# Filler matmuls on TensorE between the layer-2 result products and the per-chunk transposes in the third block

A Trainium2 kernel in raw Bass, reviewed for correctness before it was run.

## The reference

~~~python
import numpy as np
import jax
import jax.numpy as jnp
def _softmax(x, axis=-1):
    return jax.nn.softmax(x, axis=axis)
def _gelu(x):
    return jax.nn.gelu(x, approximate=True)
def _silu(x):
    return jax.nn.silu(x)
def _sigmoid(x):
    return jax.nn.sigmoid(x)
def _layernorm(x, axis=-1, eps=1e-05):
    m = jnp.mean(x, axis=axis, keepdims=True)
    v = jnp.var(x, axis=axis, keepdims=True)
    return (x - m) / jnp.sqrt(v + eps)
def _scatter_add(tgt, idx, src, axis=0):
    return tgt.at[idx].add(src)
def _segment_sum(src, seg, n):
    return jax.ops.segment_sum(src, seg, n)
kernel_name = 'mk_gnn_resnorm_d4_gnn_r8_b9cd20'
def setup_inputs(seed: int=0):
    np.random.seed(seed)
    _w = jnp.asarray
    def _rec_inputs():
        import jax
        import jax.numpy as jnp
        _gk = jax.random.key(seed)
        x = -0.0001006 + 1 * jax.random.normal(jax.random.fold_in(_gk, 1), (6250, 96), jnp.float32)
        _s = jax.random.randint(jax.random.fold_in(_gk, 2), (50000,), 0, 6250, jnp.int32)
        _d = jax.random.randint(jax.random.fold_in(_gk, 3), (50000,), 0, 6250, jnp.int32)
        _loop = jnp.arange(6250, dtype=jnp.int32)
        src = jnp.concatenate([_s, _d, _loop])
        dst = jnp.concatenate([_d, _s, _loop])
        _o = jnp.argsort(dst, stable=True)
        src = src[_o]
        dst = dst[_o]
        edge_attr_4 = 0.000714719 + 1.00021 * jax.random.normal(jax.random.fold_in(_gk, 12), (106250, 4), jnp.float32)
        edge_weight = jax.random.uniform(jax.random.fold_in(_gk, 14), (106250,), jnp.float32, 0.0, 1)
        return (x, src, dst, edge_attr_4, edge_weight)
    x, src, dst, edge_attr_4, edge_weight = _rec_inputs()
    def _L0_gnn_setup():
        import jax, jax.numpy as jnp
        import numpy as np
        N_NODES = 6250
        N_EDGES = 100000
        IN_DIM = 96
        HID = 96
        def _gcn_conv(x, src, dst, norm, W, b, n_nodes):
            xw = x @ W
            msg = xw[src] * norm[:, None]
            agg = jax.ops.segment_sum(msg, dst, num_segments=n_nodes)
            return agg + b
        key = jax.random.key(seed)
        k1, k2, k3, k4 = jax.random.split(key, 4)
        x = jax.random.normal(k1, (N_NODES, IN_DIM), dtype=jnp.float32)
        edge_index = jax.random.randint(k2, (2, N_EDGES), 0, N_NODES, dtype=jnp.int64)
        s1 = 1.0 / np.sqrt(IN_DIM)
        s2 = 1.0 / np.sqrt(HID)
        W1 = jax.random.normal(k3, (IN_DIM, HID), dtype=jnp.float32) * s1
        b1 = jnp.zeros((HID,), dtype=jnp.float32)
        W2 = jax.random.normal(k4, (HID, HID), dtype=jnp.float32) * s2
        b2 = jnp.zeros((HID,), dtype=jnp.float32)
        return {'x': x, 'edge_index': edge_index, 'W1': W1, 'b1': b1, 'W2': W2, 'b2': b2}
    _L0_gnn_all = _L0_gnn_setup()
    _L0_gnn_in = {k: v for k, v in _L0_gnn_all.items() if k in ('W1', 'b1', 'W2', 'b2')}
    del _L0_gnn_all
    def _L1_gnn_setup():
        import jax, jax.numpy as jnp
        import numpy as np
        N = 6250
        E = 100000
        D = 96
        def _mean_aggr(h, src, dst, num_nodes):
            msgs = h[src]
            summed = jax.ops.segment_sum(msgs, dst, num_segments=num_nodes)
            deg = jax.ops.segment_sum(jnp.ones((src.shape[0],), h.dtype), dst, num_segments=num_nodes)
            return summed / jnp.maximum(deg, 1.0)[:, None]
        def _sage_conv(h, src, dst, Wl, bl, Wr, num_nodes):
            agg = _mean_aggr(h, src, dst, num_nodes)
            return agg @ Wl.T + bl + h @ Wr.T
        key = jax.random.key(seed)
        ks = jax.random.split(key, 8)
        s = 1.0 / np.sqrt(D)
        return {'x': jax.random.normal(ks[0], (N, D), dtype=jnp.float32), 'edge_index': jax.random.randint(ks[1], (2, E), 0, N, dtype=jnp.int64), 'Wl1': jax.random.normal(ks[2], (D, D), dtype=jnp.float32) * s, 'bl1': jnp.zeros((D,), dtype=jnp.float32), 'Wr1': jax.random.normal(ks[3], (D, D), dtype=jnp.float32) * s, 'Wl2': jax.random.normal(ks[4], (D, D), dtype=jnp.float32) * s, 'bl2': jnp.zeros((D,), dtype=jnp.float32), 'Wr2': jax.random.normal(ks[5], (D, D), dtype=jnp.float32) * s}
    _L1_gnn_all = _L1_gnn_setup()
    _L1_gnn_in = {k: v for k, v in _L1_gnn_all.items() if k in ('Wl1', 'bl1', 'Wr1', 'Wl2', 'bl2', 'Wr2')}
    del _L1_gnn_all
    def _L2_gnn_setup():
        import jax, jax.numpy as jnp
        import numpy as np
        N_NODES = 6250
        N_EDGES = 100000
        D_FEAT = 96
        D_OUT = 96
        key = jax.random.key(seed)
        ks = jax.random.split(key, 6)
        feat = jax.random.normal(ks[0], (N_NODES, D_FEAT), dtype=jnp.float32)
        affine = jax.random.uniform(ks[1], (N_EDGES,), dtype=jnp.float32)
        mlp_w = jax.random.normal(ks[2], (D_OUT, 2 * D_FEAT), dtype=jnp.float32) * (1.0 / np.sqrt(2 * D_FEAT))
        mlp_b = jax.random.normal(ks[3], (D_OUT,), dtype=jnp.float32) * 0.01
        src_idx = jax.random.randint(ks[4], (N_EDGES,), 0, N_NODES, dtype=jnp.int64)
        dst_idx = jax.random.randint(ks[5], (N_EDGES,), 0, N_NODES, dtype=jnp.int64)
        return {'feat': feat, 'affine': affine, 'mlp_w': mlp_w, 'mlp_b': mlp_b, 'src_idx': src_idx, 'dst_idx': dst_idx}
    _L2_gnn_all = _L2_gnn_setup()
    _L2_gnn_in = {k: v for k, v in _L2_gnn_all.items() if k in ('mlp_w', 'mlp_b')}
    del _L2_gnn_all
    def _L3_gnn_setup():
        import jax, jax.numpy as jnp
        import numpy as np
        EPS = 1e-05
        def _mlp(h, W, b, gamma, beta):
            h = jax.nn.relu(h @ W + b)
            mu = jnp.mean(h, axis=0)
            var = jnp.mean(jnp.square(h - mu), axis=0)
            return gamma * (h - mu) * jax.lax.rsqrt(var + EPS) + beta
        key = jax.random.key(seed)
        ks = jax.random.split(key, 10)
        N, E, C_in, C_out, E_dim = (6250, 100000, 96, 96, 4)
        x = jax.random.normal(ks[0], (N, C_in), dtype=jnp.float32)
        edge_index = jax.random.randint(ks[1], (2, E), 0, N, dtype=jnp.int64)
        edge_attr = jax.random.normal(ks[2], (E, E_dim), dtype=jnp.float32)
        s = lambda fan_in: 1.0 / np.sqrt(fan_in)
        W_node = jax.random.uniform(ks[3], (C_in, C_out), jnp.float32, -s(C_in), s(C_in))
        b_node = jnp.zeros((C_out,), jnp.float32)
        g_node = jnp.ones((C_out,), jnp.float32)
        beta_node = jnp.zeros((C_out,), jnp.float32)
        W_edge = jax.random.uniform(ks[4], (E_dim, C_out), jnp.float32, -s(E_dim), s(E_dim))
        b_edge = jnp.zeros((C_out,), jnp.float32)
        g_edge = jnp.ones((C_out,), jnp.float32)
        beta_edge = jnp.zeros((C_out,), jnp.float32)
        M_in = 2 * C_in + C_out
        W_msg = jax.random.uniform(ks[5], (M_in, C_out), jnp.float32, -s(M_in), s(M_in))
        b_msg = jnp.zeros((C_out,), jnp.float32)
        g_msg = jnp.ones((C_out,), jnp.float32)
        beta_msg = jnp.zeros((C_out,), jnp.float32)
        return dict(x=x, edge_index=edge_index, edge_attr=edge_attr, W_node=W_node, b_node=b_node, g_node=g_node, beta_node=beta_node, W_edge=W_edge, b_edge=b_edge, g_edge=g_edge, beta_edge=beta_edge, W_msg=W_msg, b_msg=b_msg, g_msg=g_msg, beta_msg=beta_msg)
    _L3_gnn_all = _L3_gnn_setup()
    _L3_gnn_in = {k: v for k, v in _L3_gnn_all.items() if k in ('W_node', 'b_node', 'g_node', 'beta_node', 'W_edge', 'b_edge', 'g_edge', 'beta_edge', 'W_msg', 'b_msg', 'g_msg', 'beta_msg')}
    del _L3_gnn_all
    return {'x': x, 'src': src, 'dst': dst, 'edge_attr_4': edge_attr_4, 'edge_weight': edge_weight, 'L0_gnn_W1': _L0_gnn_in['W1'], 'L0_gnn_b1': _L0_gnn_in['b1'], 'L0_gnn_W2': _L0_gnn_in['W2'], 'L0_gnn_b2': _L0_gnn_in['b2'], 'L1_gnn_Wl1': _L1_gnn_in['Wl1'], 'L1_gnn_bl1': _L1_gnn_in['bl1'], 'L1_gnn_Wr1': _L1_gnn_in['Wr1'], 'L1_gnn_Wl2': _L1_gnn_in['Wl2'], 'L1_gnn_bl2': _L1_gnn_in['bl2'], 'L1_gnn_Wr2': _L1_gnn_in['Wr2'], 'L2_gnn_mlp_w': _L2_gnn_in['mlp_w'], 'L2_gnn_mlp_b': _L2_gnn_in['mlp_b'], 'L3_gnn_W_node': _L3_gnn_in['W_node'], 'L3_gnn_b_node': _L3_gnn_in['b_node'], 'L3_gnn_g_node': _L3_gnn_in['g_node'], 'L3_gnn_beta_node': _L3_gnn_in['beta_node'], 'L3_gnn_W_edge': _L3_gnn_in['W_edge'], 'L3_gnn_b_edge': _L3_gnn_in['b_edge'], 'L3_gnn_g_edge': _L3_gnn_in['g_edge'], 'L3_gnn_beta_edge': _L3_gnn_in['beta_edge'], 'L3_gnn_W_msg': _L3_gnn_in['W_msg'], 'L3_gnn_b_msg': _L3_gnn_in['b_msg'], 'L3_gnn_g_msg': _L3_gnn_in['g_msg'], 'L3_gnn_beta_msg': _L3_gnn_in['beta_msg']}
def reference(x, src, dst, edge_attr_4, edge_weight, L0_gnn_W1, L0_gnn_b1, L0_gnn_W2, L0_gnn_b2, L1_gnn_Wl1, L1_gnn_bl1, L1_gnn_Wr1, L1_gnn_Wl2, L1_gnn_bl2, L1_gnn_Wr2, L2_gnn_mlp_w, L2_gnn_mlp_b, L3_gnn_W_node, L3_gnn_b_node, L3_gnn_g_node, L3_gnn_beta_node, L3_gnn_W_edge, L3_gnn_b_edge, L3_gnn_g_edge, L3_gnn_beta_edge, L3_gnn_W_msg, L3_gnn_b_msg, L3_gnn_g_msg, L3_gnn_beta_msg):
    import jax
    import jax.numpy as jnp
    def _L0_gnn_ref(x, edge_index, W1, b1, W2, b2):
        import jax, jax.numpy as jnp
        import numpy as np
        N_NODES = 6250
        N_EDGES = 100000
        IN_DIM = 96
        HID = 96
        def _gcn_conv(x, src, dst, norm, W, b, n_nodes):
            xw = x @ W
            msg = xw[src] * norm[:, None]
            agg = jax.ops.segment_sum(msg, dst, num_segments=n_nodes)
            return agg + b
        n_nodes = x.shape[0]
        loops = jnp.arange(n_nodes, dtype=edge_index.dtype)
        src = jnp.concatenate([edge_index[0], loops])
        dst = jnp.concatenate([edge_index[1], loops])
        deg = jax.ops.segment_sum(jnp.ones(dst.shape, dtype=x.dtype), dst, num_segments=n_nodes)
        dinv = jnp.where(deg > 0, jax.lax.rsqrt(deg), 0.0)
        norm = dinv[src] * dinv[dst]
        h = jax.nn.relu(_gcn_conv(x, src, dst, norm, W1, b1, n_nodes))
        h = jax.nn.relu(_gcn_conv(h, src, dst, norm, W2, b2, n_nodes))
        return h
    def _L1_gnn_ref(x, edge_index, Wl1, bl1, Wr1, Wl2, bl2, Wr2):
        import jax, jax.numpy as jnp
        import numpy as np
        N = 6250
        E = 100000
        D = 96
        def _mean_aggr(h, src, dst, num_nodes):
            msgs = h[src]
            summed = jax.ops.segment_sum(msgs, dst, num_segments=num_nodes)
            deg = jax.ops.segment_sum(jnp.ones((src.shape[0],), h.dtype), dst, num_segments=num_nodes)
            return summed / jnp.maximum(deg, 1.0)[:, None]
        def _sage_conv(h, src, dst, Wl, bl, Wr, num_nodes):
            agg = _mean_aggr(h, src, dst, num_nodes)
            return agg @ Wl.T + bl + h @ Wr.T
        src, dst = (edge_index[0], edge_index[1])
        n = x.shape[0]
        h = _sage_conv(x, src, dst, Wl1, bl1, Wr1, n)
        h = jax.nn.relu(h)
        h = _sage_conv(h, src, dst, Wl2, bl2, Wr2, n)
        return h
    def _L2_gnn_ref(feat, affine, mlp_w, mlp_b, src_idx, dst_idx):
        import jax, jax.numpy as jnp
        import numpy as np
        N_NODES = 6250
        N_EDGES = 100000
        D_FEAT = 96
        D_OUT = 96
        msgs = feat[src_idx] * affine[:, None]
        agg = jax.ops.segment_sum(msgs, dst_idx, num_segments=feat.shape[0])
        gcn_feat = jnp.concatenate([feat, agg], axis=-1)
        out = gcn_feat @ mlp_w.T + mlp_b
        return out
    def _L3_gnn_ref(x, edge_index, edge_attr, W_node, b_node, g_node, beta_node, W_edge, b_edge, g_edge, beta_edge, W_msg, b_msg, g_msg, beta_msg):
        import jax, jax.numpy as jnp
        import numpy as np
        EPS = 1e-05
        def _mlp(h, W, b, gamma, beta):
            h = jax.nn.relu(h @ W + b)
            mu = jnp.mean(h, axis=0)
            var = jnp.mean(jnp.square(h - mu), axis=0)
            return gamma * (h - mu) * jax.lax.rsqrt(var + EPS) + beta
        node_feat = _mlp(x, W_node, b_node, g_node, beta_node)
        edge_feat = _mlp(edge_attr, W_edge, b_edge, g_edge, beta_edge)
        row, col = (edge_index[0], edge_index[1])
        message = jnp.concatenate([x[row], x[col], edge_feat], axis=1)
        message = _mlp(message, W_msg, b_msg, g_msg, beta_msg)
        agg = jax.ops.segment_sum(message, col, num_segments=node_feat.shape[0])
        return agg + node_feat
    edge_index = jnp.stack([src, dst])
    x = _layernorm(x + _L0_gnn_ref(x, edge_index, L0_gnn_W1, L0_gnn_b1, L0_gnn_W2, L0_gnn_b2), axis=-1)
    x = _layernorm(x + _L1_gnn_ref(x, edge_index, L1_gnn_Wl1, L1_gnn_bl1, L1_gnn_Wr1, L1_gnn_Wl2, L1_gnn_bl2, L1_gnn_Wr2), axis=-1)
    x = _layernorm(x + _L2_gnn_ref(x, edge_weight, L2_gnn_mlp_w, L2_gnn_mlp_b, src, dst), axis=-1)
    x = _layernorm(x + _L3_gnn_ref(x, edge_index, edge_attr_4, L3_gnn_W_node, L3_gnn_b_node, L3_gnn_g_node, L3_gnn_beta_node, L3_gnn_W_edge, L3_gnn_b_edge, L3_gnn_g_edge, L3_gnn_beta_edge, L3_gnn_W_msg, L3_gnn_b_msg, L3_gnn_g_msg, L3_gnn_beta_msg), axis=-1)
    return x
_drawn_inputs = setup_inputs
def setup_inputs(seed=0):
    import zlib
    import numpy as np
    out = dict(_drawn_inputs(seed))
    spreads = {'L0_gnn_b1': (0.0, 0.1),
     'L0_gnn_b2': (0.0, 0.1),
     'L1_gnn_bl1': (0.0, 0.1),
     'L1_gnn_bl2': (0.0, 0.1),
     'L3_gnn_b_node': (0.0, 0.309),
     'L3_gnn_g_node': (1.0, 0.6),
     'L3_gnn_beta_node': (0.0, 0.632),
     'L3_gnn_b_edge': (0.0, 0.1),
     'L3_gnn_g_edge': (1.0, 0.2),
     'L3_gnn_beta_edge': (0.0, 0.271),
     'L3_gnn_b_msg': (0.0, 0.1),
     'L3_gnn_g_msg': (1.0, 0.2),
     'L3_gnn_beta_msg': (0.0, 0.1)}
    factors = {'L2_gnn_mlp_b': 31.099}
    for name, (base, spread) in spreads.items():
        noise = np.random.default_rng([zlib.crc32(name.encode()), seed]).standard_normal(out[name].shape)
        drawn = base * np.exp(spread * noise) if base else spread * noise
        out[name] = jnp.asarray(drawn.astype(out[name].dtype))
    for name, factor in factors.items():
        out[name] = (out[name] * factor).astype(out[name].dtype)
    return out
~~~

## The kernel before

This version passed the check below.

Parts that the change does not touch are left out, as marked.

~~~python
import concourse.bass as bass
from concourse import mybir
from contextlib import ExitStack
def build(nc, x, pairs, weight_rows, edges, tails, mats_dram, rows_dram, bias_rows, cols, w_edge, out, N, E, F, FE):
    mats = list(mats_dram)
    fp32, bf16, fp16, i32 = mybir.dt.float32, mybir.dt.bfloat16, mybir.dt.float16, mybir.dt.int32
    ALU, ACT, AX = mybir.AluOpType, mybir.ActivationFunctionType, mybir.AxisListType
    P, U = 128, 8
    GE = P * U
    NG = -(-E // GE)
    NG += -NG % 4
    NT = NG * U
    FT, RT = E // P, E % P
    NPAD_E = NG * GE - E
    NB = -(-N // P)
    CB = 7
    assert NB % CB == 0 and F % 32 == 0 and F < P and RT
    NCH = NB // CB
    CW = CB * P
    NP = NB * P
    AW = NP + P
    MAXK = -(-N // P) + 1
    WIN, WIN_MUL, WIN_SHIFT = 80, 205, 14
    assert all((x * WIN_MUL >> WIN_SHIFT) >= x // WIN for x in range(N + P)) and (WIN - 1) * WIN_MUL >> WIN_SHIFT == 0
    MAXW = ((N + P) * WIN_MUL >> WIN_SHIFT) + 1
    EPS = 1e-5
    FAR = 1.0e6
    MISS = 4096.0
    WN, VW = 5, 25
    NV, NVT = 10, N // (10 * WN)
    BW = VW * WN
    KW = NB * WN
    KWE = KW + KW % 2
    EV = -(-VW // 4)
    assert N == NV * NVT * WN and NVT <= P and BW <= P and 2 * KW <= 512 and VW % 4 == 1 and E > P
    NBLK, GFIRST = 39, 80
    NODE0 = NBLK * BW
    NGATH = NG - GFIRST
    NTILE = NBLK * VW
    GT = GFIRST * U
    assert NODE0 <= N and NGATH > 0
    WBLK, WFIRST = 22, 44
    PAIRS, PB, PT = WBLK // 2, 2 * BW, 2 * VW
    NODEW, NTW, NWG = WBLK * BW, WBLK * VW, NG - WFIRST
    NVW = -(-NTW // NVT)
    assert WBLK % 2 == 0 and PB * 4 <= 1024 and 4 * NVT <= 512 and NVW == 5 and NODEW <= NODE0 and WFIRST <= GFIRST
    ctx = ExitStack()
    with ctx:
        def sb(name, shape, dt=fp32):
            return ctx.enter_context(nc.sbuf_tensor(name, shape, dt))
        def pb(name, shape, dt=fp32):
            return ctx.enter_context(nc.psum_tensor(name, shape, dt))
        def sem(name):
            return ctx.enter_context(nc.semaphore(name))
        table = nc.dram_tensor("table", (NP, F), fp32, kind="Internal").ap()
        qtable = nc.dram_tensor("qtable", (AW, 3 * F), bf16, kind="Internal").ap()
        degrow = nc.dram_tensor("degrow", (NB, P), fp32, kind="Internal").ap()
        UH, PARTS = U // 2, 6
        KE = PARTS * UH * FE
        UF4 = UH * FE
        ECH = P // UF4
        EGC = NG // ECH
        EPIECE = ((0, EGC - EGC // 2), (EGC - EGC // 2, EGC // 2))
        ECOLS, E_PARTS = EGC * 2 * P, (0, 1, 2, 0, 1, 0)
        assert P % UF4 == 0 and NG % ECH == 0 and len(E_PARTS) == PARTS and ECOLS == NT * FE
        eaT_dram = nc.dram_tensor("eaT_dram", (ECH, KE, ECOLS), bf16, kind="Internal").ap()
        keys_dram = nc.dram_tensor("keys_dram", (P, NTW), fp32, kind="Internal").ap()
        slos_dram = nc.dram_tensor("slos_dram", (P, NTW), fp16, kind="Internal").ap()
        blocks_dram = nc.dram_tensor("blocks_dram", (NBLK, P, NB * P), bf16, kind="Internal").ap()
        parts_dram = nc.dram_tensor("parts_dram", (NP, 3 * F), bf16, kind="Internal").ap()
        idx_all = sb("idx_all", [P, NG, U], i32)
        dstrel = sb("dstrel", [P, NG, U])
        X = sb("X", [P, NB, F])
        TAB = sb("TAB", [P, NB, F])
# ... lines 75 to 78 left out
        RB = spare[:, 0:NB * F].rearrange("p (b f) -> p b f", f=F)
        ea_all = spare[:, 0:ECOLS]
        M = sb("M", [F + 1, len(mats), F])
# ... lines 82 to 122 left out
        ARENA = 82272 // 4
# ... lines 124 to 137 left out
        EA_END = NG * 2 * KE * 2
# ... lines 139 to 143 left out
        KEYS = 6
# ... lines 145 to 170 left out
        third = Carve(0, 4 * ARENA)
        wadj = third(NB * PB).rearrange("p (b n) -> p b n", n=PB)
        assert third.at >= EA_END
        ew_all = third(NT).rearrange("p (g u) -> p g u", u=U)
# ... lines 175 to 190 left out
        WKEYS = 7
# ... lines 192 to 200 left out
        R = [tail[:, t_at:t_at + F], R1]
# ... lines 202 to 209 left out
        ps6 = ps67[:, 0:4, :].rearrange("p b n -> p (b n)")
        ps7 = ps67[:, 4:8, :].rearrange("p b n -> p (b n)")
        psA = [ps01, ps23]
        def mat(name):
# ... lines 214 to 236 left out
        FULL_H, LAST_T = FT // UH, FT % UH
        assert FULL_H + 1 == NG * 2 and 0 < LAST_T < UH
        EA_LOADS, EA_STORES = ECH + 2, ECH * PARTS
        NW = NV * NVT
# ... lines 241 to 258 left out
        BIAS_ROW = {"L0W1": "L0b1", "L0W2": "L0b2", "L2WaT": "L2b"}
# ... lines 260 to 264 left out
        HV = NV // 2
# ... lines 266 to 280 left out
        with nc.Block() as block:
            @block.vector
            def _(eng):
                N_DVE = 92
# ... lines 285 to 410 left out
            def _(eng):
# ... lines 412 to 430 left out
                CU = UH * FE
# ... lines 432 to 486 left out
            def _(eng):
# ... lines 488 to 491 left out
                eng.wait_ge(s_dve, step["spread"])
                nc.tensor.matmul(ps23[:, 0, 0:NG], spread_in[0:NG, 0, :], ident[0:NG, 0:NG], start=True, stop=True)
                nc.tensor.matmul(ps23[:, 4, 0:NG], spread_in[0:NG, 1, :], ident[0:NG, 0:NG], start=True, stop=True).then_inc(s_pe, 1)
                eng.wait_ge(s_bias, 16 * len(bias_rows))
                eng.wait_ge(s_mask, 4)
                nc.tensor.matmul(flat(ps45[:, 0:4, :])[:, 0:5 * F], ones_row[0:1, :], brow[0:1, 0:5, :].rearrange("a b f -> a (b f)"),
                                 start=True, stop=True).then_inc(s_pe, 1)
                for h in range(2):
                    for i, (name, source) in enumerate((("rel", run_c), ("src", run_d))):
# ... lines 501 to 511 left out
                eng.wait_ge(s_dve, step["ok"])
                nc.tensor.matmul(ok_ps, ones_row[0:1, :], ok, start=True, stop=True).then_inc(s_pe, 1)
            @block.scalar
            def _(eng):
# ... lines 516 to 567 left out
        ROUNDS = 5
        l_rows = [sem(f"l_rows{r}") for r in range(1, ROUNDS)]
        LAYER = {1: "L0W1", 2: "L0W2", 3: "L1Wl1T", 4: "L1Wl2T"}
        NODE_W = {3: "L1Wr1T", 4: "L1Wr2T"}
        NU = NBLK + NGATH
        spots = [3.0 + k * (NBLK - 4.4) / (NGATH - 1) for k in range(NGATH)]
        order = sorted([(i + 1.0, 0, i) for i in range(NBLK)] + [(spots[k], 1, k) for k in range(NGATH)])
        UNITS = [(kind == 0, i) for _, kind, i in order]
        SPOT = [[p for p, (is_block, i) in enumerate(UNITS) if is_block == want] for want in (False, True)]
# ... lines 577 to 584 left out
        STRAY, RB_FIRST, RB_STEP = 4, 7, 2
        EARLY = NODE0 - P
        NEARLY = EARLY // CW
        EARLY_AT = {SPOT[1][-(-(c + 1) * CW // BW) - 1] + 3 + (c == 0) * 8: c for c in range(NEARLY)}
        PAIRED = range(2, ROUNDS - 1)
        assert UNITS[0][0] and UNITS[1][0] and UNITS[NU - 2][0] and UNITS[NU - 1][0] and max(EARLY_AT) == NU - 3
        assert max(EARLY_AT) < NU - 1 and min(EARLY_AT) >= RB_FIRST + RB_STEP * (NCH - 1) + 2 and len(EARLY_AT) == NEARLY
        STRAY_GATHER = sum(p <= STRAY + 1 for p in SPOT[0]) - 1
        PRE, AHEAD = 7, 6
        HOTS_AT = {}
# ... lines 595 to 600 left out
        PROW = U * 3 * F // 2
        gat_rows = [work_all[:, i * PROW:(i + 1) * PROW].bitcast(bf16).rearrange("p (u c) -> p u c", c=3 * F) for i in range(3)]
        l_rel = small[:, U:U + 1]
        l_ps = [ps6[0:F + 1, P:2 * P], ps7[0:F + 1, P:2 * P]]
        hot = work_all[:, 0:NP // 2].bitcast(bf16)
        HALF = -(-4 * CW // WN)
        row_ps = [ps01, ps23, ps45]
        degT_ps = ps45[:, 4, 0:NB]
        apply_ps = [flat(ps45[:, 0:4, :])[:, 0:3 * F], flat(ps45[:, 4:8, :])[:, 0:3 * F]]
        place_ps = [ps6[0:F + 1, 0:P], ps7[0:F + 1, 0:P]]
        turn_ps = ps67
        s1, v1 = [small[:, 16 + 8 * i:16 + 8 * i + CB] for i in range(2)], [small[:, 32 + 8 * i:32 + 8 * i + CB] for i in range(2)]
# ... lines 613 to 624 left out
        with nc.Block() as block:
# ... lines 626 to 680 left out
            def _(eng):
                S = strays(eng)
# ... lines 683 to 857 left out
            def _(eng):
                S = strays(eng)
# ... lines 860 to 1085 left out
            def _(eng):
                S = strays(eng)
                def build_block(t):
# ... lines 1089 to 1093 left out
                    nc.tensor.matmul(both[:, :, (v % 2) * WN:(v % 2 + 1) * WN], srchot[(t // 4) % 3][:, t % 4, :],
                                     keyhot[t % KEYS][:, 0:KW].rearrange("p (b d) -> p b d", d=WN), start=True, stop=True).then_inc(built, 1)
                def count(c):
                    eng.wait_ge(hot_up, 1 if c < 4 else 2)
                    if c >= 3:
                        eng.wait_ge(deg_rows, c - 2)
                    for h in range(2):
                        last = nc.tensor.matmul(flat(row_ps[c % 3][0:F + 1, 4 * h:4 * h + 4, :])[:, 0:CW // 2], ones_bf[:, :],
                                                hot[:, c * CW + h * CW // 2:c * CW + (h + 1) * CW // 2], start=True, stop=True)
                    last.then_inc(counted, 1)
                def place(n):
# ... lines 1105 to 1109 left out
                def stray_products(r, n_next):
                    with eng.Fori(0, S) as i:
# ... lines 1112 to 1116 left out
                        if r == 0:
                            last = nc.tensor.matmul(l_ps[n_next % 2], l_rows_sb[:, 0:F + 1], l_oh, start=True, stop=True)
                        for part in range(3 if r else 0):
                            last = nc.tensor.matmul(l_ps[n_next % 2][0:F, :], l_rows_sb[:, part * F:(part + 1) * F], l_oh,
# ... lines 1121 to 1147 left out
                def node_product(r, c):
# ... lines 1149 to 1152 left out
                    for j in range(CB):
                        last = nc.tensor.matmul(ps23[:, j, 0:F], xT[0:F, j * P:(j + 1) * P], mat(NODE_W[r]), start=True, stop=True)
                    last.then_inc(rb_mm, 1)
                def product(r, c):
# ... lines 1157 to 1163 left out
                    for j in range(CB):
                        b = c * CB + j
                        out_ps = psA[c % 2][:, j, 0:F]
                        if r < 3:
                            last = nc.tensor.matmul(out_ps, aggX[:, b * P:(b + 1) * P], M[:, mats.index(LAYER[r]), :], start=True, stop=True)
                        else:
                            last = nc.tensor.matmul(out_ps, aggT[:, b * P:(b + 1) * P], mat(LAYER[r]), start=True, stop=True)
                    last.then_inc(prod, 1)
                def block_in(m):
# ... lines 1173 to 1281 left out
        NROW = 6
        summed, acc_done, added = sem("summed"), sem("acc_done"), sem("added")
        gathered = [sem(f"gathered{i}") for i in range(4)] + got[0:2]
        GOT = [0] * 4 + [(ROUNDS - 1) * NGATH // 3 * (16 * U)] * 2
# ... lines 1286 to 1289 left out
        W_GATHERED = [GOT[r] + -(-(NWG - r) // NROW) * (16 * U) for r in range(NROW)]
        M_GATHERED = [-(-(NG - r) // NROW) * (16 * U) for r in range(NROW)]
# ... lines 1292 to 1301 left out
        NODE_TILES = 3
        NODE_UNITS = -(-NB // NODE_TILES)
        node_xT = [work[2][0:F + 1, i * NODE_TILES * P:(i + 1) * NODE_TILES * P] for i in range(2)]
        node_T_ps = ps7[0:F, 0:NODE_TILES * P]
        node_ps = ps7[:, 0:NODE_TILES * F].rearrange("p (b f) -> p b f", f=F)
        newT = [work[0], work[2]]
        p_T, p_xT, p_pmm, p_p, p_tab = sem("p_T"), sem("p_xT"), sem("p_pmm"), sem("p_p"), sem("p_tab")
# ... lines 1309 to 1315 left out
        def dense_ps(m):
            bank = ((m + 1) * (PT // 2) + 3) % 4
            return flat((ps01, ps23)[bank // 2][0:F, bank % 2 * 4:bank % 2 * 4 + 4, :])[:, 0:PB]
        STEPS = PT + NB
        TOTAL = PAIRS * STEPS
        GROUP_AT = {(2 * k + 1) * TOTAL // (2 * NWG): k for k in range(NWG)}
        EDGE_AT = {(2 * e + 1) * TOTAL // (2 * NG): e for e in range(NG)}
        SUM_AT = {s + 4: k for s, k in GROUP_AT.items()}
        ADD_AT = {(m + 1) * STEPS: m for m in range(PAIRS - 1)}
        NODE_AT = {8 + (TOTAL - 40) * i // NODE_UNITS: i for i in range(NODE_UNITS)}
        NODE_LAG = 4
# ... lines 1327 to 1333 left out
        LN_FIRST, LN_SECOND = 2, 1
# ... lines 1335 to 1352 left out
        with nc.Block() as block:
            @block.gpsimd
            def _(eng):
                S = strays(eng)
# ... lines 1357 to 1389 left out
            def _(eng):
# ... lines 1391 to 1404 left out
                def evacuate(q):
                    eng.wait_ge(built, BUILT0 + 2 * q + 2)
                    m, j = divmod(q, PT // 2)
                    if m and j == 0:
                        eng.wait_ge(wapplied, m)
                    nc.scalar.activation(wadj[:, :, 2 * j * WN:2 * (j + 1) * WN], build_ps[q % 4], ACT.Copy).then_inc(evac, 1)
                def edge_sums(e):
                    eng.wait_ge(er_ps, e + 1)
# ... lines 1413 to 1436 left out
            def _(eng):
                S = strays(eng)
# ... lines 1439 to 1451 left out
                link(nc.vector.tensor_copy(wwin[:, 0:4 * NVT], ps6[:, 0:4 * NVT]))
                link(nc.vector.tensor_copy(wwin[:, 4 * NVT:NTW], ps7[:, 0:NTW - 4 * NVT]))
                def keys(t):
                    if t >= WKEYS:
# ... lines 1456 to 1497 left out
                def add_dense(m, groups):
                    eng.wait_ge(wapplied, m + 1)
                    if groups:
                        eng.wait_ge(acc_done, groups)
                    nc.vector.tensor_tensor(aggT[:, m * PB:(m + 1) * PB], aggT[:, m * PB:(m + 1) * PB], dense_ps(m), ALU.add).then_inc(added, 1)
                def add_stats(e):
                    eng.wait_ge(er_stat, e + 1)
# ... lines 1505 to 1542 left out
                        eng.wait_ge(nd_out, c - 1)
                    link(nc.vector.tensor_tensor(t, psA[c % 2][:, 0:CB, 0:F], RB[:, c * CB:(c + 1) * CB, :], ALU.add))
                    eng.sem_inc(nd_read, 1)
                    ln_first(link, t, s1r[c % 2])
                    eng.sem_inc(nd_var, 1)
                    link.done()
                def second(c):
                    link = Chain(eng, nd_link, min(4 * c + 6, 4 * NCH - 1), 1)
                    ln_second(eng, link, lambda j: X[:, c * CB + j, :], ttr[c % 2], s1r[c % 2], v1r[c % 2], c).then_inc(nd_out, 1)
                first(0)
                for c in range(1, NCH):
                    first(c)
                    second(c - 1)
                second(NCH - 1)
                eng.wait_ge(nd_sum, NCH)
                nc.vector.memset(aggT[:, :], 0.0)
            @block.tensor
            def _(eng):
                S = strays(eng)
                eng.wait_ge(w_runs, 16 * NVW)
                for v in range(NVW):
                    last = nc.tensor.transpose((ps6, ps7)[v // 4][:, v % 4 * NVT:(v % 4 + 1) * NVT], wruns[0:NVT, v * P:(v + 1) * P], ident[0:NVT, 0:NVT])
                last.then_inc(nd_bias, 1)
                def turn_rows(i):
                    if i:
                        eng.wait_ge(nd_evac, ND0 + i)
                    for j, b in enumerate(node_tiles(i)):
                        last = nc.tensor.transpose(node_T_ps[:, j * P:(j + 1) * P], X[:, b, :], ident[:, :])
                    last.then_inc(nd_T, 1)
                def node_product(i):
                    eng.wait_ge(nd_xT, ND0 + i + 1)
                    for j in range(len(node_tiles(i))):
                        last = nc.tensor.matmul(node_ps[:, j, :], node_xT[i % 2][:, j * P:(j + 1) * P], M[:, mats.index("L2WaT"), :], start=True, stop=True)
                    last.then_inc(nd_mm, 1)
                def stray_products():
                    eng.sem_inc(loop_gate, 1)
                    with eng.Fori(0, S) as i:
                        n = i + S * ROUNDS
                        eng.wait_ge(l_hot, n + 1)
                        eng.wait_ge(l_acc, n + 1)
                        eng.wait_ge(ws_rows, i * 16 + 16)
                        nc.tensor.matmul(sum_ps, stray_row, woh[1][:, 0, :], start=True, stop=True).then_inc(l_sum, 1)
                    eng.wait_ge(l_acc, S * (ROUNDS + 1) + 1)
                def build_tile(t):
                    eng.wait_ge(keys_up, BUILT0 + t + 1)
                    q = t // 2
                    if t % 2 == 0 and q >= 4:
                        eng.wait_ge(evac, EVAC0 + q - 3)
                    if t % PT == 6 and t > PT:
                        eng.wait_ge(added, t // PT)
                    nc.tensor.matmul(build_ps[q % 4][:, :, (t % 2) * WN:(t % 2 + 1) * WN], wsrchot[t % WKEYS],
                                     wkeyhot[t % WKEYS][:, 0:KW].rearrange("p (b d) -> p b d", d=WN), start=True, stop=True).then_inc(built, 1)
                def apply(m, b):
                    if b == 0:
                        eng.wait_ge(evac, EVAC0 + (m + 1) * PT // 2)
                    last = nc.tensor.matmul(dense_ps(m), X[:, b, :], wadj[:, b, :], start=b == 0, stop=b == NB - 1)
                    if b == NB - 1:
                        last.then_inc(wapplied, 1)
                def edge_features(e):
                    c, g = divmod(e, EGC)
                    i = int(g >= EPIECE[1][0])
                    if g == EPIECE[i][0]:
                        eng.wait_ge(ea_in[i], 16 * (c + 1))
                    if e:
                        eng.wait_ge(er_relu, e)
                    for u in range(U):
                        last = nc.tensor.matmul(er_banks[0:F, u, :], w6[:, u % UH, :], ea_ring[i][:, g - EPIECE[i][0], u // UH, :], start=True, stop=True)
                    last.then_inc(er_ps, 1)
                def sums(k):
                    eng.wait_ge(gathot_up, HOT0 + k + 1)
                    if k:
                        eng.wait_ge(acc_done, k)
                    eng.wait_ge(gathered[k % NROW], w_gathered(k))
                    for u in range(U):
                        last = nc.tensor.matmul(sum_ps[:, 0:WIN], wrows[k % NROW][:, u, :], woh[k % 2][:, u, 0:WIN], start=u == 0, stop=u == U - 1)
                    last.then_inc(summed, 1)
                eng.wait_ge(k_link, 12)
                stray_products()
                for s in range(TOTAL):
                    t = built_at(s)
                    if t is not None:
                        build_tile(t)
                    else:
                        apply(s // STEPS, s % STEPS - PT)
                    if s in NODE_AT:
                        turn_rows(NODE_AT[s])
                    if s - NODE_LAG in NODE_AT:
                        node_product(NODE_AT[s - NODE_LAG])
                    if s in GROUP_AT:
                        sums(GROUP_AT[s])
                    if s in EDGE_AT:
                        edge_features(EDGE_AT[s])
                eng.wait_ge(acc_done, NWG)
                eng.wait_ge(added, PAIRS)
                def result_product(c):
                    if c > 1:
                        eng.wait_ge(nd_read, c - 1)
                    for j in range(CB):
                        b = c * CB + j
                        last = nc.tensor.matmul(psA[c % 2][:, j, 0:F], aggT[:, b * P:(b + 1) * P], mat("L2WbT"), start=True, stop=True)
                    last.then_inc(nd_sum, 1)
                def turn_result(c):
                    eng.wait_ge(nd_out, c + 1)
                    if c:
                        eng.wait_ge(p_xT, c)
                    for j in range(CB):
                        last = nc.tensor.transpose(ps45[0:F, j, :], X[:, c * CB + j, :], ident[:, :])
                    last.then_inc(p_T, 1)
                def source_product(c):
                    eng.wait_ge(p_xT, c + 1)
                    if c:
                        eng.wait_ge(p_p, c)
                    for j in range(CB):
                        last = nc.tensor.matmul(ps67[:, j, 0:F], newT[c % 2][0:F, j * P:(j + 1) * P], mat("Wsrc"), start=True, stop=True)
                    last.then_inc(p_pmm, 1)
                for c in range(3):
                    result_product(c)
                eng.wait_ge(er_relu, NG)
                for c in range(NCH):
                    turn_result(c)
                    if c + 3 < NCH:
                        result_product(c + 3)
                    source_product(c)
        bn = sb("bn", [F, 40])
        bn_sd, bn_pe, bn_link = sem("bn_sd"), sem("bn_pe"), sem("bn_link")
        BN_LINKS = 9
        def bcol(i):
            return bn[:, i:i + 1]
        def batchnorm(eng, link, total, square, count, gamma, beta, at, var_up, sd_up, n):
            mean, var, tmp, scale, shift = bcol(at + 2), bcol(at + 3), bcol(at + 4), bcol(at), bcol(at + 1)
            link(nc.vector.tensor_scalar(mean, total, 1.0 / count, None, ALU.mult))
            link(nc.vector.tensor_scalar(var, square, 1.0 / count, None, ALU.mult))
            link(nc.vector.tensor_tensor(tmp, mean, mean, ALU.mult))
            link(nc.vector.tensor_tensor(var, var, tmp, ALU.subtract))
            link(nc.vector.tensor_scalar(var, var, 0.0, None, ALU.max))
            eng.sem_inc(var_up, 1)
            eng.wait_ge(sd_up, n + 1)
            link(nc.vector.reciprocal(var, var))
            link(nc.vector.tensor_tensor(scale, var, cvec(gamma), ALU.mult))
            link(nc.vector.tensor_tensor(tmp, mean, scale, ALU.mult))
            link(nc.vector.tensor_tensor(shift, cvec(beta), tmp, ALU.subtract))
        def batch_stddev(eng, at, var_up, sd_up, n):
            eng.wait_ge(var_up, n + 1)
            nc.scalar.activation(bcol(at + 3), bcol(at + 3), ACT.Sqrt, bias=eps_col[0:F, 0:1]).then_inc(sd_up, 1)
        bn_var = sem("bn_var")
        def edge_constants(engine, eng):
            if engine == "scalar":
                batch_stddev(eng, 0, bn_var, bn_sd, 0)
            if engine == "tensor":
                eng.wait_ge(bn_link, BN_LINKS + 4)
                nc.tensor.matmul(ps23[0:1, 0, 0:F], bcol(1), mat("Wfeat"), start=True, stop=True).then_inc(bn_pe, 1)
            if engine == "vector":
                link = Chain(eng, bn_link, 0, EDGE_LINKS)
                link(nc.vector.tensor_scalar(bcol(6), cvec("b_edge"), 0.0, None, ALU.max))
                link(nc.vector.tensor_tensor(bcol(7), bcol(6), bcol(6), ALU.mult))
                link(nc.vector.scalar_tensor_tensor(out=est[:, 0:1], in0=bcol(6), scalar=-float(NPAD_E), in1=est[:, 0:1],
                                                    op0=ALU.mult, op1=ALU.add))
                link(nc.vector.scalar_tensor_tensor(out=est[:, 1:2], in0=bcol(7), scalar=-float(NPAD_E), in1=est[:, 1:2],
                                                    op0=ALU.mult, op1=ALU.add))
                batchnorm(eng, link, est[:, 0:1], est[:, 1:2], E, "g_edge", "beta_edge", 0, bn_var, bn_sd, 0)
                eng.wait_ge(bn_pe, 1)
                link(nc.vector.tensor_tensor(crow[0:1, :], ps23[0:1, 0, 0:F], bias("b_msg"), ALU.add))
                link(nc.vector.tensor_scalar(mat("Wfeat"), mat("Wfeat"), bcol(0), None, ALU.mult))
                link.done()
        EDGE_LINKS = BN_LINKS + 6
        qparts = [t[:, :].bitcast(bf16)[:, 0:CB * 3 * F].rearrange("p (b t f) -> p b t f", t=3, f=F) for t in (big, big3)]
        qst3 = [t[:, :].bitcast(bf16)[:, 0:CB * 3 * F].rearrange("p (b c) -> p b c", c=3 * F) for t in (big, big3)]
        qf = TAB[:, 0:CB, :]
        qpad = flat(oh[0]).bitcast(bf16)[:, 0:3 * F]
        nodesT = [work[2], work[3]]
        p_mm, p_q, p_r = sem("p_mm"), sem("p_q"), sem("p_r")
        p_link, p_split, p_qmm = sem("p_link"), sem("p_split"), sem("p_qmm")
        m_q = [sem("m_q0"), sem("m_q1")]
        Q_STORED = [16 * (NCH - NCH // 2) + 16, 16 * (NCH // 2) + 16]
        v_link = sem("v_link")
        MSG0 = NG + 24
        names = "oh ohb ohT ohTs er ers pre hs relu sq msq".split()
        q = {name: sem(f"q_{name}") for name in names}
        q_win = [sem("q_win0"), sem("q_win1")]
        q_pass, f_stat, f_deg = sem("q_pass"), sem("f_stat"), sem("f_deg")
        tabf = TAB[:, :, :].rearrange("p b f -> p (b f)")
        UF = U * F
        h32, hsum = [tabf[:, r * UF:(r + 1) * UF] for r in range(2)], big3[:, 0:UF]
        sqbuf = [work[1 + r][:, 0:UF].rearrange("p (u f) -> p u f", f=F) for r in range(2)]
        UW = U * WIN
        oh32 = [o.rearrange("p (u n) -> p u n", n=WIN) for o in (
            flat(oh[0])[:, 0:UW], flat(oh[1])[:, 0:UW], *(tabf[:, 2 * UF + i * UW:2 * UF + (i + 1) * UW] for i in range(2)))]
        ohb = [tabf[:, 2 * UF + 2 * UW:2 * UF + 3 * UW].bitcast(bf16)[:, r * UW:(r + 1) * UW].rearrange("p (u n) -> p u n", n=WIN) for r in range(2)]
        ohT_sb = big2[0:WIN, :].bitcast(bf16)[:, 0:GE].rearrange("p (u e) -> p u e", e=P)
        ohT_ps = ps45[0:WIN, 0:4, :].rearrange("p b n -> p (b n)").bitcast(bf16).rearrange("p (u e) -> p u e", e=P)
        NODE_SQ, NODE_BN, NODE_MM, NODE_TILES = 4, 12, 14, 3
        NADD = -(-NB // NODE_TILES)
        NODE_AT = {NODE_MM + 2 * i: i for i in range(NADD)}
        assert NODE_SQ + NCH < NODE_BN and max(NODE_AT) + 1 < NG
        nb_var, nb_sd, nb_link, nf_add = sem("nb_var"), sem("nb_sd"), sem("nb_link"), sem("nf_add")
        NB_LINKS = BN_LINKS + 5
        sq_scratch = tabf[0:F, 2 * UF + 3 * UW:2 * UF + 3 * UW + CW]
        assert 2 * UF + 3 * UW + CW <= NB * F
        node_cols, nodes_scale = work[3][0:F, 2 * F:3 * F + 1], work[3][0:F + 1, F:2 * F]
        node_ps = [t[:, P + 1:P + 1 + NODE_TILES * F].rearrange("p (b f) -> p b f", f=F) for t in (ps6, ps7)]
        first_pass = bcol(38)
        with nc.Block() as block:
            @block.gpsimd
            def _(eng):
                K = passes(eng)
                with eng.Fori(0, K) as k:
                    for g in range(NG):
                        eng.wait_ge(q["hs"], k * NG + max(g - NROW + 3, 2))
                        if g == NROW - 1:
                            eng.wait_ge(q_pass, k + 1)
                        eng.sem_inc(loop_gate, 1)
                        for u in range(U):
                            eng.indirect_dma_start(
                                out=rows[g % NROW][:, u, :], out_offset=None, in_=table[:, :],
                                in_offset=bass.IndirectOffsetOnAxis(ap=idx_all[:, g, u:u + 1], axis=0)).then_inc(gathered[g % NROW], 16)
            @block.sync
            def _(eng):
                K = passes(eng)
                eng.wait_ge(p_split, 1)
                for r in range(2):
                    eng.dma_start(qtable[NP + r * (P // 2):NP + (r + 1) * (P // 2), :], qpad[r * (P // 2):(r + 1) * (P // 2), :]).then_inc(m_q[r], 16)
                for c in range(NCH):
                    eng.wait_ge(p_split, c + 2)
                    eng.dma_start(qtable[c * CW:(c + 1) * CW, :].rearrange("(b p) f -> p b f", p=P), qst3[c % 2]).then_inc(m_q[c % 2], 16)
                for r in range(2):
                    eng.wait_ge(m_q[r], Q_STORED[r])
                eng.dma_start(aggX[F:F + 1, 0:NP], degrow.rearrange("(a b) p -> a (b p)", a=1)).then_inc(f_deg, 16)
                eng.wait_ge(f_deg, 16)
                with eng.Fori(0, K) as k:
                    eng.wait_ge(q_pass, k + 1)
                    eng.sem_inc(loop_gate, 1)
                    for g in range(NG):
                        at = eng.value_load(basek_i[0:1, g:g + 1], min_val=0, max_val=NP)
# ... lines 1776 to 1785 left out
            def _(eng):
                K = passes(eng)
# ... lines 1788 to 1793 left out
                def node_features(c):
                    eng.wait_ge(p_mm, c + 1)
                    w = min(CW, N - c * CW) - 4 * P
                    if w < CW - 4 * P:
                        nc.scalar.activation(rT[:, c * CW + 4 * P + w:(c + 1) * CW], ps7[0:F, w:CW - 4 * P], ACT.Relu, bias=cvec("b_node"))
                    nc.scalar.activation(rT[:, c * CW:c * CW + 4 * P], ps6[0:F, :], ACT.Relu, bias=cvec("b_node"),
                                         accum_out=bcol(24 + 2 * c))
                    nc.scalar.activation(rT[:, c * CW + 4 * P:c * CW + 4 * P + w], ps7[0:F, 0:w], ACT.Relu, bias=cvec("b_node"),
                                         accum_out=bcol(25 + 2 * c)).then_inc(p_r, 1)
                for c in range(NCH):
# ... lines 1804 to 1847 left out
            def _(eng):
                K = passes(eng)
# ... lines 1850 to 1880 left out
                with eng.Fori(0, K) as k:
# ... lines 1882 to 1907 left out
                    def accumulate_sums(g, r):
                        add = accumulate(eng, aggT, g, (ps6, ps7)[r][0:F, 0:WIN])
                        eng.wait_ge(summed, k * NG + MSG0 + g + 5)
                        eng.wait_ge(acc_done, k * NG + MSG0 + g + 2)
                        add().then_inc(acc_done, 1)
                        wait("msq", g - 1)
                        nc.vector.tensor_tensor(msq[:, :], msq[:, :], (ps6, ps7)[r][0:F, P:P + 1], ALU.add).then_inc(q["msq"], 1)
                    def node_norm():
                        nlink = Chain(eng, nb_link, k * NB_LINKS, NB_LINKS)
# ... lines 1917 to 1926 left out
                    def step(g, nlink):
# ... lines 1928 to 1939 left out
                        if g == NODE_BN + 2:
                            nlink(nc.vector.tensor_copy(nodes_scale, node_ps[(NODE_BN + 1) % 2][0:F + 1, 0, :]))
                            nlink.done()
                    hots(0, 0, free=True)
                    hots(1, 1, free=True)
                    transposed(0, 0)
                    transposed(1, 1)
# ... lines 1947 to 1956 left out
            def _(eng):
                K = passes(eng)
                eng.sem_inc(summed, MSG0 - NWG + 4)
                edge_constants("tensor", eng)
                def turn_nodes(c):
# ... lines 1962 to 1965 left out
                    last.then_inc(p_T, 1)
                def products(c):
                    eng.wait_ge(p_xT, NCH + c + 1)
                    eng.wait_ge(p_q, c + 1)
                    for j in range(CB):
                        last = nc.tensor.matmul(ps45[:, j, 0:F], nodesT[c % 2][0:F, j * P:(j + 1) * P], mat("Wdst"), start=True, stop=True)
                    last.then_inc(p_qmm, 1)
                    if c:
                        eng.wait_ge(p_r, c)
                    nc.tensor.matmul(ps6[0:F, :], mat("Wnode"), nodesT[c % 2][0:F, 0:4 * P], start=True, stop=True)
                    nc.tensor.matmul(ps7[0:F, 0:CW - 4 * P], mat("Wnode"), nodesT[c % 2][0:F, 4 * P:CW], start=True, stop=True).then_inc(p_mm, 1)
                eng.wait_ge(bn_link, EDGE_LINKS)
                nc.tensor.matmul(ps45[:, 0, 0:F], ones_row[0:1, :], crow[0:1, :], start=True, stop=True).then_inc(bn_pe, 1)
                turn_nodes(0)
                for c in range(NCH):
                    if c + 1 < NCH:
                        turn_nodes(c + 1)
                    products(c)
                eng.wait_ge(p_xT, 2 * NCH)
                eng.wait_ge(p_r, NCH)
                eng.wait_ge(p_q, NCH + 1)
                with eng.Fori(0, K) as k:
                    def wait(name, g):
                        eng.wait_ge(q[name], k * NG + g + 3)
                    def operands(g, s):
# ... lines 1991 to 2000 left out
                        for u in range(U):
                            last = nc.tensor.matmul(ps01[0:F, u, :], w6[:, u % UH, :], ea_chunk[c % 2][:, e, u // UH, :], start=True, stop=True)
                        last.then_inc(q["er"], 1)
                    def preact(g, r, half):
# ... lines 2005 to 2008 left out
                        for u in range(U):
                            nc.tensor.matmul(ps23[:, u, 0:F], big[0:F, u * P:(u + 1) * P], mat("Wfeat"), start=True, stop=False)
                            for part in range(3):
                                last = nc.tensor.matmul(ps23[:, u, 0:F], ohT_sb[:, u, :], qwin[r][0:WIN, part * F:(part + 1) * F],
                                                        start=False, stop=part == 2)
                        last.then_inc(q["pre"], 1)
                    def node_result(i):
                        if i == 0:
                            eng.wait_ge(nb_link, k * NB_LINKS + NB_LINKS)
                        for j, b in enumerate(range(i * NODE_TILES, min(NB, (i + 1) * NODE_TILES))):
                            nc.tensor.matmul(node_ps[(NODE_MM + 2 * i) % 2][:, j, :], spare[0:F + 1, b * P:(b + 1) * P], nodes_scale, start=True, stop=True)
                    def sums(g, s):
                        r = s % 2
# ... lines 2022 to 2026 left out
                        eng.wait_ge(acc_done, k * NG + MSG0 + g + 1)
                        ps = (ps6, ps7)[r]
                        for u in range(U):
                            nc.tensor.matmul(ps[0:F, 0:WIN], h32[r][:, u * F:(u + 1) * F], oh32[s][:, u, :], start=(u == 0), stop=(u == U - 1))
# ... lines 2031 to 2053 left out
        FINAL_LINKS = BN_LINKS + 5
# ... lines 2055 to 2057 left out
        HALF_N = N // 2
        with nc.Block() as block:
# ... lines 2060 to 2102 left out
            def _(eng):
# ... lines 2104 to 2106 left out
                for c in range(NCH):
                    if c >= 2:
                        eng.wait_ge(f_read, c - 1)
                    for j in range(CB):
                        b = c * CB + j
                        last = nc.tensor.matmul(psA[c % 2][:, j, 0:F], aggX[:, b * P:(b + 1) * P], sums_scale, start=True, stop=True)
                    last.then_inc(f_T, 1)
            @block.sync
# ... lines 2115 to 2124 left out
MATS = ["L0W1", "L0W2", "L1Wl1T", "L1Wr1T", "L1Wl2T", "L1Wr2T", "L2WaT", "L2WbT", "Wnode", "Wsrc", "Wdst", "Wfeat"]
ROWS = ["L0b1", "L0b2", "L1bl1", "L1bl2", "L2b", "b_msg"]
COLS = ["b_edge", "g_edge", "beta_edge", "b_node", "g_node", "beta_node", "g_msg", "beta_msg"]
def kernel(**inputs):
# ... lines 2129 to 2132 left out
    N, F = a["x"].shape
    E, FE = a["edge_attr_4"].shape
# ... lines 2135 to 2146 left out
    def given(name, array):
        array = np.ascontiguousarray(array)
        arrays[f"in_{name}"] = array
        return nc.dram_tensor(f"in_{name}", array.shape, mybir.dt.from_np(array.dtype), kind="ExternalInput").ap()
    x = given("x", a["x"])
    P = 128
    full = E // P
    edges, tails = {}, {}
    UH = 4
# ... lines 2156 to 2169 left out
    out = nc.dram_tensor("out_x", (N, F), mybir.dt.float32, kind="ExternalOutput").ap()
# ... lines 2171 to 2173 left out
~~~

## The change

TensorE has little to do after the first three result products, while it waits for the edge statistics and the first layer-norm chunk, and its clock may fall back in that gap. The change adds a helper, `stay_busy`, that issues ten matmuls over operands already in SBUF and drops the result into part of `ps7`. No engine reads that result. The transposes and source products that follow should then start on a warm array.

~~~diff
--- before.py
+++ after.py
@@ -1654,10 +1654,14 @@
                         eng.wait_ge(p_p, c)
                     for j in range(CB):
                         last = nc.tensor.matmul(ps67[:, j, 0:F], newT[c % 2][0:F, j * P:(j + 1) * P], mat("Wsrc"), start=True, stop=True)
                     last.then_inc(p_pmm, 1)
+                def stay_busy(products):
+                    for b in range(products):
+                        nc.tensor.matmul(ps7[0:F, 0:PB], X[:, 0, :], wadj[:, b, :], start=True, stop=True)
                 for c in range(3):
                     result_product(c)
+                stay_busy(10)
                 eng.wait_ge(er_relu, NG)
                 for c in range(NCH):
                     turn_result(c)
                     if c + 3 < NCH:
~~~

## The check

The check is the build for the chip, then a run in the instruction-level simulator with its race detector on. The run must end, and the outputs must be finite and agree with the reference within bounds. The ways it can end:

A. it passes
B. a data race: two accesses to the same memory (SBUF, PSUM or DRAM) that nothing orders, a PSUM bank conflict among them
C. a semaphore race: a wait that different increments can meet, or an increment or clear that is not ordered with a wait and can change what the wait sees
D. deadlock or hang: instructions wait on each other for ever, whether the build finds the cycle, the simulator stops, or the run times out
E. NaN or inf turns up in an output or on the way
F. wrong values: finite, but they differ from the reference by more than the check allows
G. a read of memory that was never written or still holds another tile's data, or an access out of bounds
H. the build refuses the kernel: no space, an operand or instruction that the hardware rules do not allow, or a check of the builder such as low-precision accumulation
I. the chip stops the program with an error

## The review, before the run

The change adds ten instructions to one engine. Each reads `X[:, 0, :]` and `wadj[:, b, :]` for b = 0..9 and writes `ps7[0:F, 0:PB]`. They carry no semaphore and no wait of their own, so their order comes only from the TensorE waits and increments around them.

**Build rules.** PB = 2 * 125 = 250 fp32 columns, or 1000 bytes, which fits one 2 KiB bank. The operand pair is the one `apply` already uses: `X[:, b, :]` against `wadj[:, b, :]`, 128 partitions, F = 96 output rows. b reaches 9 and NB is 49. The assert `third.at >= EA_END` (39936 bytes) fits an fp32 `wadj` of 49000 bytes, so the dtypes match. Safe.

**Semaphore counts.** Nothing is incremented or waited on, so no count moves. No deadlock and no semaphore race follows.

**Initialisation and numerics.** Every slice of `wadj` was written by `evacuate` for the last m, and `wait_ge(added, PAIRS)` places the fillers after the last dense product. `start=True` overwrites the output. `source_product` later overwrites the columns it uses with `start=True`. No value of the result depends on the fillers.

**`ps7`.** Its earlier users include `node_T_ps` and `node_ps`. `turn_rows` waits on `nd_evac` before reusing the bank. The last node unit's evacuation has no direct TensorE wait here. One path runs through `nd_read`, which `first(0)` raises after reading `RB`. `first(0)` needs only tiles 0 to 6 of `RB`, so this holds only if Vector or Scalar finished all evacuations first. The hidden lines probably give that by program order. `source_product` was safer because it waits on `p_xT`. The Trainium skill's PSUM page says two engines touching one bank and quadrant at once is an error, so this is a second suspicion.

**`wadj`.** It is carved from the shared arena. No visible line of this phase reuses the first ten slices, but the buffers `ttr` are hidden.

**`X[:, 0, :]`.** This deserves the least trust. Vector runs `first(0)`, `first(1)`, `second(0)`, `first(2)` and so on. `second(0)` calls `ln_second(eng, link, lambda j: X[:, c * CB + j, :], ...)` and raises `nd_out`. With c = 0 and CB = 7 it writes tiles 0 to 6 of `X`. `turn_result(0)` confirms this, since it waits `nd_out` >= 1 and then transposes those tiles as the new x. The fillers read tile 0 of the same tensor.

- Is the write ordered before the fillers? The last relevant TensorE wait before them is in `result_product(2)`: `eng.wait_ge(nd_read, c - 1)`, that is `nd_read` >= 1. `first(0)` raises it with `eng.sem_inc(nd_read, 1)`, before `second(0)`. TensorE has not yet waited on `nd_out`. Not ordered.
- Is the write ordered after the fillers? That needs a TensorE increment issued after them. The next one is `last.then_inc(p_T, 1)` in `turn_result(0)`, which itself follows `wait_ge(nd_out, 1)`. `second(0)` cannot wait for it without a cycle, and the old version ended. `nd_sum` reaches 3 before the fillers, so waiting on it proves nothing about them. Not ordered.

The two accesses are therefore unordered whatever the hidden lines hold. They are also close in time. Ten fp32 matmuls of 250 columns begin soon after `first(0)`'s add, and Vector reaches `second(0)` a few 672-element operations later. The following `wait_ge(er_relu, NG)` stands after the reads and protects nothing.

Before the change, the last TensorE readers of old `X` were the `apply` products and the node transposes. Vector's `add_dense` waits `wapplied` for the former. The new read falls outside that protection. The stale or mixed value would never reach an output, but a race detector judges the access and not its use.

Chances: A 5%, B 90%, C 1%, D 1%, E 0.5%, F 0.5%, G 1%, H 0.5%, I 0.5%.

Forecast: B

## The result

The version failed with a data race.

~~~text
RaceCondition: Single-core race (core 0)
READ(arena) without proper synchronization with prior op WRITE(arena) that updates m_ea0 to 16, but this READ only waited on m_ea0 >= 0. The prior op is SDMA packets on HWDGE queue of SP (qSPDynamicHW) engines 0,1,2,3,4,5,6,7,8,9,10,11,12,13,14,15 (#335 on engine 0).
Prior Instruction I-25334 :  SP DMACopy wait:S[wapplied]>=11 out=[dt.bfloat16@arena_set:[[41136, 96], [1, 3328]]] in=[dt.bfloat16@eaT_dram_set:[[3328, 96], [1, 3328]]] queue=qSPDynamicHW mode=Copy oob_is_err=True cce_op=AluOpType.bypass single_packet=False ant_dge_precooked=True  update:S[m_ea0]+=16
Current Instruction I-34278 :  PE Matmult out=[dt.float32@ps67_set+512:[[1024, 96], [1, 250]]] in=[dt.float32@arena_set:[[20568, 128], [1, 250]], dt.float32@X_set:[[4704, 128], [1, 96]]] start_tensor_calc=True stop_tensor_calc=True tile_size=(128, 128) tile_position=(0, 0) 
~~~

## The repair

A later version passed the same check. Against the failing version:

~~~diff
--- before.py
+++ after.py
@@ -1651,19 +1651,19 @@
                 def source_product(c):
                     eng.wait_ge(p_xT, c + 1)
                     if c:
                         eng.wait_ge(p_p, c)
                     for j in range(CB):
                         last = nc.tensor.matmul(ps67[:, j, 0:F], newT[c % 2][0:F, j * P:(j + 1) * P], mat("Wsrc"), start=True, stop=True)
                     last.then_inc(p_pmm, 1)
                 def stay_busy(products):
                     for b in range(products):
-                        nc.tensor.matmul(ps7[0:F, 0:PB], X[:, 0, :], wadj[:, b, :], start=True, stop=True)
+                        nc.tensor.matmul(ps7[:, 0:PB], ident[:, :], wadj[:, NB - 1 - b, :], start=True, stop=True)
                 for c in range(3):
                     result_product(c)
                 stay_busy(10)
                 eng.wait_ge(er_relu, NG)
                 for c in range(NCH):
                     turn_result(c)
                     if c + 3 < NCH:
                         result_product(c + 3)
                     source_product(c)
~~~

## Why

**What the message names.** The current instruction is a filler. Its output `ps67_set+512` with 250 columns is `ps7[0:F, 0:PB]`. Its arena operand has no offset and 250 columns, which is `wadj[:, 0, :]`, so it is the trip with b = 0.

The prior instruction is an SP load from `eaT_dram`. It writes 96 partitions of 3328 bf16 elements at arena offset 0 and raises `m_ea0` to 16.

**The bytes.** `third = Carve(0, 4 * ARENA)` places `wadj` at the start of the arena, and the operand's missing offset confirms it. PB is 250 fp32 columns, so slice b holds bytes 1000b to 1000b + 999 of each partition. The load fills 3328 * 2 = 6656 bytes, from 0 to 6655. It covers slices 0 to 5 whole and part of slice 6, so seven of the ten fillers read bytes of this load in partitions 0 to 95.

**Why nothing orders the two.** The one wait printed on the load is `wapplied` >= 11. PAIRS is 22 / 2 = 11, and `apply` raises `wapplied` once per pair, on its last product. That count means TensorE has finished with `wadj`, so SP may reuse the space.

In TensorE's order the last `apply` comes first. Then come the waits on `acc_done` and `added`, three result products, and the fillers. They read `wadj` again after the signal that released it. TensorE never waits on `m_ea0` before them, hence "only waited on m_ea0 >= 0". Nor does the load's printed wait cover the fillers, since that count was reached before them.

**The repair.** The change that removes the reported pair is `wadj[:, NB - 1 - b, :]`. It reads slices 48 down to 39, bytes 39000 to 48999, clear of the 6656 bytes. This cures the reported conflict by moving the read away. It adds no ordering, so it holds only while nothing reuses those upper slices at that time. The passing run shows that nothing conflicted there.

Replacing `X[:, 0, :]` by `ident[:, :]` does not bear on the reported conflict. It removes a second exposure: `second(0)` writes tiles 0 to 6 of `X`, and no visible wait or increment orders that write with the filler's read. Widening the output to `ps7[:, 0:PB]` follows from `ident` having 128 columns, and cures nothing itself.

**What is not settled.** The failing run reports one race. Whether the `X` pair would have been reported next is not run, and neither half of the repair was run alone. The SP lines and the place of the second `ea_chunk` buffer are left out, so whether the remaining three fillers also met a load in flight is not known. `ps7` is settled for the repaired version: it writes the same columns on more partitions at the same place, and it passed.

## On a chip

By the code shown, the overlap changes no output: the fillers merely read the reused bytes, their product goes to `ps7`, no visible line reads it, and `source_product` overwrites the columns it uses with `start=True`. The Trainium skill's SBUF page says DMA and engine accesses use separate ports, so the overlap should not slow the load either. Left-out readers of `ps7` are not excluded, and no run on a chip is shown.

## The review in hindsight

The letter was right, but the place given the least trust was not the one reported. The review chose B on `X[:, 0, :]` against `second(0)`. The run neither confirms nor refutes that argument, though the repair also drops the operand.

The reported operand was `wadj`. There the review wrote: "No visible line of this phase reuses the first ten slices, but the buffers `ttr` are hidden." It kept the doubt open but looked towards Vector's buffers. The SP load is in lines left out, so missing the exact instruction is no fault.

Two visible signs deserved more weight. The first is that `wapplied` reaching PAIRS marks the last protected read of `wadj`, and the fillers come after it. The second is `assert third.at >= EA_END`: it makes what is carved after `wadj` start past the edge-attribute area while `wadj` itself starts at 0, which suggests that edge-attribute data and `wadj` share the arena's first bytes at some time. The review used that assert only to infer the dtype.

The `ps7` suspicion was rightly left below `X`; the repaired version keeps that bank and passed.

## What to carry to other kernels

A filler instruction whose result is discarded still reads and writes real memory, and the race detector judges those accesses. Before adding one, find the semaphore that announces the last use of each operand, and check whether the filler comes after it. In a carved arena, compute the byte range and look for prefetches gated on that semaphore; operands that stay constant once written leave no later reuse to look for, but their first write and the filler's PSUM output still need the same check.
